# A change to a kernel

A Trainium2 kernel in raw Bass. Each change is traced through the code before it is run; then its result is given, and at the end why.

## The inputs

From the reference program:

~~~python
kernel_name = 'mk_dlrm_tower_d1_rec_r8_6635b7'
~~~

The reference program's inputs, by name, type and shape:

~~~text
r_dense_x: float32 [2048, 128]
ids: int32 [2048, 26]
tbl_0: float32 [125000, 128]
tbl_1: float32 [1000, 128]
tbl_2: float32 [12500, 128]
tbl_3: float32 [12500, 128]
tbl_4: float32 [12500, 128]
tbl_5: float32 [1000, 128]
tbl_6: float32 [12500, 128]
tbl_7: float32 [1250, 128]
tbl_8: float32 [1000, 128]
tbl_9: float32 [12500, 128]
tbl_10: float32 [1250, 128]
tbl_11: float32 [1250, 128]
tbl_12: float32 [1000, 128]
tbl_13: float32 [1000, 128]
tbl_14: float32 [1000, 128]
tbl_15: float32 [1250, 128]
tbl_16: float32 [12500, 128]
tbl_17: float32 [12500, 128]
tbl_18: float32 [12500, 128]
tbl_19: float32 [1250, 128]
tbl_20: float32 [1250, 128]
tbl_21: float32 [1000, 128]
tbl_22: float32 [1250, 128]
tbl_23: float32 [1250, 128]
tbl_24: float32 [1000, 128]
tbl_25: float32 [1000, 128]
W_top1: float32 [479, 512]
b_top1: float32 [512]
W_top2: float32 [512, 256]
b_top2: float32 [256]
W_top3: float32 [256, 1]
~~~

## The kernel

This version passes the check below.

~~~python
from contextlib import ExitStack
import numpy as np
import concourse.bass as bass
from concourse import mybir
P = 128
B = 2048
D = 128
NF = 27
DENSE = 26
QUAD = 32
SPG = P // QUAD
GROUPS = P // SPG
TILES = B // P
BT = 4
NB = TILES // BT
SB = BT * P
ONEHOT = [1, 5, 8, 12, 13, 14, 21, 24]
GATHERED = [f for f in range(26) if f not in ONEHOT]
NG = len(GATHERED)
NO = len(ONEHOT)
OH_ROWS = 1000
OH_K = 8
OH_P = OH_ROWS // OH_K
OH_SPLIT = 112
TCH = 4
TF = (NG + TCH - 1) // TCH
GC = 4
CG = GROUPS // GC
GS = 2
IDB = 3
IR, IW = 3, 172
NS = 3
ND = 1 + NO - NS
COLUMN_OF = GATHERED + ONEHOT[NO - 1:] + ONEHOT[NO - NS:NO - 1] + [DENSE] + ONEHOT[:NO - NS]
NPAIR = NF * (NF - 1) // 2
HALF = (NF - 1) // 2
TOP = NF - HALF
PITCH = NF + HALF
ZK = 3
ZP = NPAIR // ZK
H1, H2 = 512, 256
M1, M2 = H1 // P, H2 // P
F32 = mybir.dt.float32
F32R = mybir.dt.float32r
I32 = mybir.dt.int32
ALU = mybir.AluOpType
ACT = mybir.ActivationFunctionType
JOBS = [(b, 0, SB) for b in range(NB - 1)] + [(NB - 1, 0, 2 * P), (NB - 1, 2 * P, 3 * P)]
TAIL_JOB = (NB - 1, SB - P, SB)
def pair_order():
    return [(g, (g + k) % NF) for g in range(NF) for k in range(1, HALF + 1)]
def top1_row_order():
    first = {}
    for i in range(NF):
        for j in range(i + 1, NF):
            first[(i, j)] = len(first)
    rows = []
    for a, b in pair_order():
        i, j = sorted((COLUMN_OF[a], COLUMN_OF[b]))
        rows.append(first[(i, j)])
    return rows + list(range(NPAIR, NPAIR + D))
def tile_steps(t):
    b, u = divmod(t, BT)
    last = b == NB - 1
    T = [("T", t, c) for c in range(TF)]
    G = [("G", t, c) for c in range(GC)]
    Z = [("Z", t - 1)]
    PL = [("P", t + 1)] if t + 1 < TILES else []
    O = [("O", b + 1, m) for m in range(NO)]
    def L(job):
        return [("L", job, 1, m) for m in range(M1)] + [("L", job, 2, m) for m in range(M2)] + [("L", job, 3, 0)]
    J = L(b - 1) if b else []
    N, E = L(NB - 1), L(NB)
    if t == 0:
        A = [("O", 0, m) for m in range(NO - 1)]
        S = [("S", m) for m in range(NO - 1)]
        return (S[0:4] + A[0:1] + S[4:5] + A[1:2] + S[5:6] + T[0:1] + A[2:3] + S[6:7] + T[1:2] + A[3:4] + T[2:3]
                + A[4:5] + T[3:4] + A[5:6] + T[4:5] + A[6:7] + [("P", 0)] + O[0:1] + G[0:1] + PL + G[1:2] + O[1:2] + G[2:4])
    if t == TILES - 1:
        return T[0:1] + N[4:5] + T[1:2] + N[5:6] + T[2:3] + Z + T[3:4] + N[6:7] + T[4:5] + G + E[0:4]
    if last and u == 0:
        return T[0:2] + J[0:0] + T[2:4] + Z + T[4:5] + J[0:2] + G[0:1] + PL + G[1:2] + J[2:3] + G[2:4]
    if last and u == 1:
        return T[0:2] + J[3:4] + T[2:3] + Z + T[3:5] + J[4:5] + G[0:1] + PL + G[1:2] + J[5:6] + G[2:4]
    if last:
        return T[0:2] + J[6:7] + T[2:3] + Z + T[3:5] + N[0:2] + G[0:1] + PL + G[1:2] + N[2:4] + G[2:4]
    if u == 0:
        return T[0:2] + O[0:1] + T[2:3] + Z + T[3:4] + J[0:1] + T[4:5] + O[1:2] + J[1:2] + G[0:1] + PL + G[1:4]
    if u == 1 and b == 0:
        return T[0:2] + O[2:3] + T[2:3] + Z + T[3:4] + O[3:4] + T[4:5] + G[0:1] + PL + G[1:4]
    if u == 1:
        return T[0:2] + J[2:3] + T[2:3] + O[2:3] + T[3:4] + J[3:4] + T[4:5] + Z + O[3:4] + G[0:1] + PL + G[1:4]
    if u == 2:
        return T[0:2] + J[4:5] + T[2:4] + Z + O[4:5] + T[4:5] + G[0:1] + PL + G[1:2] + O[5:6] + G[2:4]
    return T[0:2] + J[5:6] + T[2:4] + Z + O[6:7] + T[4:5] + J[6:7] + O[7:8] + G[0:1] + PL + G[1:4]
def beside(step):
    return step[0] == "L" and step[1] >= NB - 2 and step[3] % 2 == 1
END = [("Z", TILES - 1), ("L", NB, 2, 0), ("L", NB, 2, 1), ("L", NB, 3, 0)]
TAIL = [("L", 1, m) for m in range(M1)] + [("L", 2, m) for m in range(M2)] + [("L", 3, 0)]
def bank_uses():
    steps = [s for t in range(TILES) for s in tile_steps(t) if s[0] in "ZL"] + END
    return [s for s in steps if not beside(s)], [s for s in steps if beside(s)]
BACK_INDEX, PROD_INDEX = [{s: i for i, s in enumerate(uses)} for uses in bank_uses()]
def onehots_of(t):
    return [s for s in tile_steps(t) if s[0] == "O" and s[1] > 0]
def ahead_of(t):
    if t + 1 == TILES or not onehots_of(t + 1):
        return 0, 0, 0, 0
    steps = [s for s in tile_steps(t) if s[0] in "GO"]
    return (0, 6, 0, 0) if steps[-3][0] == "O" else (2, 1, 2, 1)
def order_of(b, m):
    return NO * b + m - (b > 0)
NP = NO * NB - 1
def build(nc, dense_t, ids, ids_t, w1, b1, w2, b2, w3, out, tables):
    with ExitStack() as ctx:
        def sb(name, shape, dt=F32):
            return ctx.enter_context(nc.sbuf_tensor(name, shape, dt))
        def psum(name, shape):
            return ctx.enter_context(nc.psum_tensor(name, shape, F32))
        def sem(name):
            return ctx.enter_context(nc.semaphore(name))
        ct = sb("ct", [P, 2, GROUPS, SPG, QUAD])
        gat = sb("gat", [P, GS, NG, D])
        idx = sb("idx", [P, TILES, 26], I32)
        idb = sb("idb", [P, IDB, IR, IW + 1], I32)
        tab_hi = sb("tab_hi", [P, NO, OH_K, D], F32R)
        tab_lo = sb("tab_lo", [P, NO, OH_K, D], F32R)
        ring = sb("ring", [P, OH_K, IR * IW], F32R)
        oh = sb("oh", [P, 2, ND, SB])
        oh_last = sb("oh_last", [P, NS, SB])
        rowid_i = sb("rowid_i", [P, OH_K], I32)
        rowid = sb("rowid", [P, OH_K])
        ident = sb("ident", [P, P])
        z1 = sb("z1", [P, GROUPS, NF])
        z2 = sb("z2", [P, NF, PITCH])
        zc = sb("zc", [P, NPAIR])
        zt = sb("zt", [P, ZK, SB])
        w1z = sb("w1z", [P, ZK, H1])
        w1d = sb("w1d", [P, H1])
        w2s = sb("w2s", [P, M1, H2])
        w3s = sb("w3s", [P, M2])
        b1s = sb("b1s", [P, M1])
        b2s = sb("b2s", [P, M2])
        h1 = sb("h1", [P, M1, SB])
        h2 = sb("h2", [P, M2, SB])
        front = psum("front", [P, 2, TCH, P])
        prod = psum("prod", [P, SB])
        gram = psum("gram", [P, 4, SB])
        back = psum("back", [P, SB])
        tail_banks = [front[:, i, :, :].rearrange("p f s -> p (f s)") for i in range(2)]
        tail_banks += [gram[:, i, :] for i in range(4)]
        tail_banks += [front[:, 0, 1:TCH, :].rearrange("p f s -> p (f s)")]
        ids_in = sem("ids_in")
        id_rows_in = sem("id_rows_in")
        rows_ready = sem("rows_ready")
        spread = sem("spread")
        spread_copied = sem("spread_copied")
        ids_rest_in = sem("ids_rest_in")
        dense_in = [sem(f"dense_in{i}") for i in range(2)]
        gathered = [[sem(f"gathered{i}_{c}") for c in range(TF)] for i in range(GS)]
        idb_in = [sem(f"idb_in{i}") for i in range(IDB)]
        table_in = [sem(f"table_in{m}") for m in range(NO)]
        weights_in = sem("weights_in")
        rowid_made = sem("rowid_made")
        ident_zeroed = sem("ident_zeroed")
        ident_ready = sem("ident_ready")
        rowid_ready = sem("rowid_ready")
        pads_ready = sem("pads_ready")
        hi_ready = sem("hi_ready")
        lo_ready = sem("lo_ready")
        transposed = sem("transposed")
        front_free = sem("front_free")
        built = sem("built")
        used = sem("used")
        prod_free = sem("prod_free")
        placed = sem("placed")
        gram_done = sem("gram_done")
        gram_act = sem("gram_act")
        gram_dve = sem("gram_dve")
        z1_turned = sem("z1_turned")
        z2_wrapped = sem("z2_wrapped")
        pairs_ready = sem("pairs_ready")
        back_done = sem("back_done")
        back_free = sem("back_free")
        beside_done = sem("beside_done")
        tail_done = sem("tail_done")
        tail_free = sem("tail_free")
        y_ready = sem("y_ready")
        y_out = sem("y_out")
        def fill_columns(c):
            return range(c * TCH, min((c + 1) * TCH, NG))
        def extra(t, c):
            return 1 if t < BT and c == TF - 1 else 0
        def extra_rows(t):
            return oh_last[:, 0, t * D:(t + 1) * D]
        def gathers_landed(t, c):
            return sum(len(fill_columns(c)) + extra(i, c) for i in range(t % GS, t + 1, GS))
        def raw_table(m):
            if m < 2:
                return gat[0:OH_P, GS - 1, m * OH_K:(m + 1) * OH_K, :].rearrange("p i d -> p (i d)")
            if m < 5:
                return oh[0:OH_P, 1, 2 * (m - 2):2 * (m - 1), :].rearrange("p e s -> p (e s)")
            if m < 7:
                return h1[0:OH_P, 2 * (m - 5):2 * (m - 4), :].rearrange("p m s -> p (m s)")
            return zt[0:OH_P, 0:2, :].rearrange("p k s -> p (k s)")
        id_rows = idb[0:NO, 0, :, :].rearrange("p r c -> p (r c)")[:, 0:SB]
        id_rows_f = tab_lo[0:NO, NO - 1, 0:BT, :].rearrange("p k s -> p (k s)")
        pick_row = tab_hi[0:NO, NO - 1, :, :]
        ids_homes = [h2[:, 0, :], h2[:, 1, :], zt[:, 2, :]]
        def spread_ids(m):
            return gram[:, m % 4, :]
        def gram_bank(n):
            return gram[:, n % 4, 0:CG * 2 * NF].rearrange("p (i f) -> p i f", f=2 * NF)
        def products_home(b, m):
            return oh[:, b % 2, 1 + m, :] if m < NO - NS else oh_last[:, (m + 1 - (NO - NS)) % NS, :]
        yrow = h1[0:1, 0, :]
        block = ctx.enter_context(nc.Block())
        @block.sync
        def _(sp):
            def load_idb(n):
                b, m = divmod(n + 1, NO)
                if n >= NO - 1 + IDB:
                    sp.wait_ge(built, OH_K * (n - IDB + 1))
                src = ids_t[m:m + 1, b * IR * IW:(b + 1) * IR * IW].rearrange("a (r c) -> a r c", r=IR)
                sp.dma_start(idb[:, n % IDB, :, 0:IW], src.to_broadcast([P, IR, IW])).then_inc(idb_in[n % IDB], 16)
            def load_dense(b):
                sp.dma_start(oh[:, b % 2, 0, :], dense_t[:, b * SB:(b + 1) * SB]).then_inc(dense_in[b % 2], 16)
            def store(job, columns):
                b, lo, hi = columns
                sp.wait_ge(y_ready, job + 1)
                sp.dma_start(out[b * SB + lo:b * SB + hi, :].rearrange("s a -> a s"), yrow[0:1, lo:hi]
                             ).then_inc(y_out, 16)
            sp.dma_start(idx[:, 0, :], ids[:, 0:26]).then_inc(ids_in, 16)
            sp.dma_start(id_rows, ids_t[:, 0:SB]).then_inc(id_rows_in, 16)
            for m in range(NO):
                src = tables[ONEHOT[m]].rearrange("(p k) d -> p (k d)", k=OH_K)
                for lo, hi in ((0, OH_SPLIT), (OH_SPLIT, OH_P)):
                    sp.dma_start(raw_table(m)[lo:hi, :], src[lo:hi, :]).then_inc(table_in[m], 16)
                if m == 1:
                    sp.dma_start(idx[:, 1:TILES, :], ids[:, 26:].rearrange("p (t f) -> p t f", f=26)
                                 ).then_inc(ids_rest_in, 16)
            sp.wait_ge(rows_ready, 2)
            for n in range(NO - 1, NO - 1 + IDB):
                load_idb(n)
            load_dense(0)
            sp.dma_start(w1z[0:ZP, :, :], w1[0:NPAIR, :].rearrange("(k p) n -> p k n", p=ZP)).then_inc(weights_in, 16)
            sp.dma_start(w1d[:, :], w1[NPAIR:NPAIR + D, :]).then_inc(weights_in, 16)
            sp.dma_start(w2s[:, :, :], w2.rearrange("(k p) n -> p k n", p=P)).then_inc(weights_in, 16)
            with nc.allow_non_contiguous_dma(reason="small vectors, one element per partition"):
                sp.dma_start(w3s[:, :], w3.rearrange("(k p) n -> p (k n)", p=P)).then_inc(weights_in, 16)
                sp.dma_start(b1s[:, :], b1.rearrange("(k p) -> p k", p=P)).then_inc(weights_in, 16)
                sp.dma_start(b2s[:, :], b2.rearrange("(k p) -> p k", p=P)).then_inc(weights_in, 16)
            sp.wait_ge(lo_ready, NO)
            load_dense(1)
            for b in range(NB):
                for m in range(NO):
                    if order_of(b + 1, m) + IDB < NP:
                        load_idb(order_of(b + 1, m) + IDB)
                    if m == 2 and 2 <= b + 1 < NB:
                        sp.wait_ge(back_done, BACK_INDEX[("L", b - 1, 1, M1 - 1)] + 1)
                        sp.wait_ge(placed, BT * b)
                        load_dense(b + 1)
                if b > 0:
                    store(b - 1, JOBS[b - 1])
            for job in range(NB - 1, len(JOBS)):
                store(job, JOBS[job])
            store(len(JOBS), TAIL_JOB)
            sp.wait_ge(y_out, 16 * (len(JOBS) + 1))
        @block.gpsimd
        def _(pool):
            def gather(t):
                if t == GS - 1:
                    pool.wait_ge(lo_ready, 2)
                    pool.nop(nofuse=True)
                if t >= GS:
                    pool.wait_ge(transposed, TF * (t - GS + 1))
                    pool.nop(nofuse=True)
                for c in range(TF):
                    for i in fill_columns(c):
                        f = GATHERED[i]
                        nc.gpsimd.indirect_dma_start(
                            out=gat[:, t % GS, i, :], out_offset=None, in_=tables[f][:, :],
                            in_offset=bass.IndirectOffsetOnAxis(ap=idx[:, t, f:f + 1], axis=0),
                        ).then_inc(gathered[t % GS][c], 16)
                if t < BT:
                    f = ONEHOT[NO - 1]
                    nc.gpsimd.indirect_dma_start(
                        out=extra_rows(t), out_offset=None, in_=tables[f][:, :],
                        in_offset=bass.IndirectOffsetOnAxis(ap=idx[:, t, f:f + 1], axis=0),
                    ).then_inc(gathered[t % GS][TF - 1], 16)
            nc.gpsimd.iota(rowid_i[:, :], pattern=[[1, OH_K]], base=0, channel_multiplier=OH_K).then_inc(rowid_made, 1)
            nc.gpsimd.memset(ident[:, :], 0.0).then_inc(ident_zeroed, 1)
            pool.wait_ge(ident_zeroed, 1)
            nc.gpsimd.affine_select(out=ident[:, :], in_=ident[:, :], compare_op=ALU.not_equal, fill=1.0, base=0,
                                    pattern=[[-1, P]], channel_multiplier=1).then_inc(ident_ready, 1)
            nc.gpsimd.memset(ct[:, :, :, :, NF:QUAD], 0.0).then_inc(pads_ready, 1)
            pool.wait_ge(ids_in, 16)
            pool.nop(nofuse=True)
            gather(0)
            pool.wait_ge(ids_rest_in, 16)
            pool.nop(nofuse=True)
            for t in range(1, TILES):
                gather(t)
        @block.tensor
        def _(pe):
            def transpose_fill(t, c):
                cols = fill_columns(c)
                pe.wait_ge(gathered[t % GS][c], 16 * gathers_landed(t, c))
                if TF * t + c >= 2:
                    pe.wait_ge(front_free, TF * t + c - 1)
                for n, col in enumerate(cols):
                    ins = nc.tensor.transpose(front[:, (TF * t + c) % 2, n, :], gat[:, t % GS, col, :], ident[:, :])
                if extra(t, c):
                    ins = nc.tensor.transpose(front[:, (TF * t + c) % 2, len(cols), :], extra_rows(t), ident[:, :])
                ins.then_inc(transposed, 1)
            def onehot_products(b, m):
                n = order_of(b, m)
                if n == 0:
                    pe.wait_ge(hi_ready, 1)
                    for k in range(OH_K):
                        pe.wait_ge(built, k + 1)
                        nc.tensor.matmul(prod[:, :], tab_hi[0:OH_P, m, k, :], ring[0:OH_P, k, 0:SB],
                                         start=(k == 0), stop=False)
                    pe.wait_ge(lo_ready, 1)
                    for k in range(OH_K):
                        nc.tensor.matmul(prod[:, :], tab_lo[0:OH_P, m, k, :], ring[0:OH_P, k, 0:SB],
                                         start=False, stop=(k == OH_K - 1)).then_inc(used, 1)
                    return
                if b == 0 or (b, m) == (1, NO - 1):
                    pe.wait_ge(hi_ready, m + 1)
                    pe.wait_ge(lo_ready, m + 1)
                if n > 0:
                    pe.wait_ge(prod_free, n)
                for k in range(OH_K):
                    pe.wait_ge(built, OH_K * n + k + 1)
                    nc.tensor.matmul(prod[:, :], tab_hi[0:OH_P, m, k, :], ring[0:OH_P, k, 0:SB],
                                     start=(k == 0), stop=False)
                    nc.tensor.matmul(prod[:, :], tab_lo[0:OH_P, m, k, :], ring[0:OH_P, k, 0:SB],
                                     start=False, stop=(k == OH_K - 1)).then_inc(used, 1)
            def spread_field(m):
                if m == 0:
                    pe.wait_ge(rows_ready, 2)
                if m >= 4:
                    pe.wait_ge(spread_copied, m - 3)
                nc.tensor.matmul(spread_ids(m), pick_row[:, m, :], id_rows_f, start=True, stop=True).then_inc(spread, 1)
            def gram_chunk(t, c):
                n = GC * t + c
                if n < 4:
                    pe.wait_ge(spread_copied, NO - 1)
                if c == 0:
                    pe.wait_ge(front_free, TF * (t + 1))
                    pe.wait_ge(placed, t + 1)
                    if t == 0:
                        pe.wait_ge(pads_ready, 1)
                if n >= 4:
                    pe.wait_ge(gram_act, n - 3)
                    pe.wait_ge(gram_dve, n - 3)
                for i in range(CG):
                    for h in range(2):
                        two = ct[:, t % 2, c * CG + i, 2 * h:2 * h + 2, :]
                        ins = nc.tensor.matmul(gram_bank(n)[64 * h:64 * (h + 1), i, :].rearrange("p (j f) -> p j f", j=2),
                                               two.rearrange("p j f -> p (j f)"), two[:, :, 0:NF], start=True, stop=True)
                ins.then_inc(gram_done, 1)
            def bank_clear(step):
                if step in PROD_INDEX:
                    pe.wait_ge(prod_free, NP + PROD_INDEX[step])
                elif BACK_INDEX[step] > 0:
                    pe.wait_ge(back_free, BACK_INDEX[step])
            def inputs_ready(job, n):
                if n == 1:
                    b, _, hi = JOBS[job]
                    pe.wait_ge(back_free, BACK_INDEX[("Z", BT * b + hi // P - 1)] + 1)
                    return
                for m in range((M1, M2)[n - 2]):
                    step = ("L", job, n - 1, m)
                    if step in PROD_INDEX:
                        pe.wait_ge(prod_free, NP + PROD_INDEX[step] + 1)
                    else:
                        pe.wait_ge(back_free, BACK_INDEX[step] + 1)
            def turn_pairs(t):
                pe.wait_ge(pairs_ready, t + 1)
                bank_clear(("Z", t))
                for k in range(ZK):
                    ins = nc.tensor.transpose(back[0:ZP, k * P:(k + 1) * P], zc[:, k * ZP:(k + 1) * ZP], ident[:, :])
                ins.then_inc(back_done, 1)
            def layer_block(bank, columns, n, m):
                b, lo, hi = columns
                units = slice(m * P, (m + 1) * P)
                dst = bank[:, 0:hi - lo]
                if n == 1:
                    nc.tensor.matmul(dst, w1d[:, units], oh[:, b % 2, 0, lo:hi], start=True, stop=False)
                    for k in range(ZK):
                        ins = nc.tensor.matmul(dst, w1z[0:ZP, k, units], zt[0:ZP, k, lo:hi],
                                               start=False, stop=(k == ZK - 1))
                elif n == 2:
                    for k in range(M1):
                        ins = nc.tensor.matmul(dst, w2s[:, k, units], h1[:, k, lo:hi], start=(k == 0), stop=(k == M1 - 1))
                else:
                    for k in range(M2):
                        for j in range((hi - lo) // P):
                            ins = nc.tensor.matmul(bank[QUAD * j:QUAD * j + 1, 0:P], w3s[:, k:k + 1],
                                                   h2[:, k, lo + j * P:lo + (j + 1) * P],
                                                   start=(k == 0), stop=(k == M2 - 1))
                return ins
            def layer_step(job, n, m):
                if (job, n, m) == (0, 1, 0):
                    pe.wait_ge(weights_in, 16 * 6)
                bank_clear(("L", job, n, m))
                if m == 0:
                    inputs_ready(job, n)
                if beside(("L", job, n, m)):
                    layer_block(prod, JOBS[job], n, m).then_inc(beside_done, 1)
                else:
                    layer_block(back, JOBS[job], n, m).then_inc(back_done, 1)
            pe.wait_ge(ident_ready, 1)
            for t in range(TILES):
                for kind, *q in tile_steps(t):
                    if kind == "T":
                        transpose_fill(*q)
                    elif kind == "S":
                        spread_field(*q)
                    elif kind == "O":
                        onehot_products(*q)
                    elif kind == "G":
                        gram_chunk(*q)
                    elif kind == "Z":
                        turn_pairs(*q)
                    elif kind == "L":
                        layer_step(*q)
            turn_pairs(TILES - 1)
            layer_step(NB, 2, 0)
            layer_step(NB, 2, 1)
            pe.wait_ge(back_free, BACK_INDEX[("Z", TILES - 1)] + 1)
            for i, (_, n, m) in enumerate(TAIL):
                if (n, m) == (2, 0):
                    layer_step(NB, 3, 0)
                if n > 1:
                    pe.wait_ge(tail_free, M1 if n == 2 else M1 + M2)
                layer_block(tail_banks[i], TAIL_JOB, n, m).then_inc(tail_done, 1)
        @block.scalar
        def _(act):
            def split_high(m):
                act.wait_ge(table_in[m], 32)
                nc.scalar.copy(tab_hi[0:OH_P, m, :, :].rearrange("p k d -> p (k d)"), raw_table(m)).then_inc(hi_ready, 1)
            def copy_products(b, m):
                n = order_of(b, m)
                act.wait_ge(used, OH_K * (n + 1))
                if (b, m) == (1, 0):
                    act.wait_ge(lo_ready, NO - 1)
                if b > 0 and m == NO - NS:
                    act.wait_ge(placed, BT * b)
                nc.scalar.copy(products_home(b, m), prod[:, :]).then_inc(prod_free, 1)
            def place_columns(t):
                b, u = divmod(t, BT)
                if u == 0:
                    act.wait_ge(prod_free, order_of(b + 1, 0))
                    act.wait_ge(dense_in[b % 2], 16 * (b // 2 + 1))
                if t >= 2:
                    act.wait_ge(gram_done, GC * (t - 1))
                src = oh[:, b % 2, :, u * P:(u + 1) * P].rearrange("p e (j g) -> p e j g", j=SPG)
                nc.scalar.copy(ct[:, t % 2, :, :, NG + NS:NF].rearrange("p g j e -> p e j g"), src)
                first = 1 if b == 0 else 0
                src = oh_last[:, first:NS, u * P:(u + 1) * P].rearrange("p e (j g) -> p e j g", j=SPG)
                nc.scalar.copy(ct[:, t % 2, :, :, NG + first:NG + NS].rearrange("p g j e -> p e j g"), src
                               ).then_inc(placed, 1)
            def copy_fill(t, c):
                act.wait_ge(transposed, TF * t + c + 1)
                cols = fill_columns(c)
                n = len(cols) + extra(t, c)
                src = front[:, (TF * t + c) % 2, 0:n, :].rearrange("p f (j g) -> p f j g", j=SPG)
                nc.scalar.copy(ct[:, t % 2, :, :, cols.start:cols.start + n].rearrange("p g j f -> p f j g"), src
                               ).then_inc(front_free, 1)
            def copy_gram(t, c):
                act.wait_ge(gram_done, GC * t + c + 1)
                if c == 0 and t > 0:
                    act.wait_ge(z1_turned, t)
                for j in (0, 1):
                    ins = nc.scalar.copy(z1[QUAD * j:QUAD * (j + 1), c * CG:(c + 1) * CG, :],
                                         gram_bank(GC * t + c)[QUAD * j:QUAD * (j + 1), :, NF * (j % 2):NF * (j % 2 + 1)])
                ins.then_inc(gram_act, 1)
            def copy_pairs(t):
                u = t % BT
                if t == 0:
                    act.wait_ge(lo_ready, NO)
                act.wait_ge(back_done, BACK_INDEX[("Z", t)] + 1)
                nc.scalar.copy(zt[0:ZP, :, u * P:(u + 1) * P], back[0:ZP, 0:ZK * P].rearrange("p (k s) -> p k s", k=ZK)
                               ).then_inc(back_free, 1)
            def finish_block(bank, columns, job, n, m, free):
                _, lo, hi = columns
                if n < 3:
                    h, bias = ((h1, b1s), (h2, b2s))[n - 1]
                    if (n, m) == (1, 0) and 0 < job < NB:
                        act.wait_ge(y_out, 16 * job)
                    nc.scalar.activation(h[:, m, lo:hi], bank[:, 0:hi - lo], ACT.Relu, bias=bias[:, m:m + 1]
                                         ).then_inc(free, 1)
                else:
                    for j in range((hi - lo) // P):
                        ins = nc.scalar.copy(yrow[0:1, lo + j * P:lo + (j + 1) * P], bank[QUAD * j:QUAD * j + 1, 0:P])
                    ins.then_inc(y_ready, 1)
                    if free is not tail_free:
                        act.wait_ge(y_ready, job + 1)
                        act.nop(nofuse=True).then_inc(free, 1)
            def finish_step(job, n, m):
                if (job, n, m) == (0, 1, 0):
                    act.wait_ge(weights_in, 16 * 6)
                if beside(("L", job, n, m)):
                    act.wait_ge(beside_done, PROD_INDEX[("L", job, n, m)] + 1)
                    finish_block(prod, JOBS[job], job, n, m, prod_free)
                else:
                    act.wait_ge(back_done, BACK_INDEX[("L", job, n, m)] + 1)
                    finish_block(back, JOBS[job], job, n, m, back_free)
            def copy_spread(m):
                act.wait_ge(spread, m + 1)
                if m >= 3:
                    act.wait_ge(built, OH_K * (m - 2))
                nc.scalar.copy(ids_homes[m % 3], spread_ids(m)).then_inc(spread_copied, 1)
            for m in range(3):
                copy_spread(m)
            split_high(0)
            split_high(1)
            for t in range(TILES):
                for kind, *q in tile_steps(t):
                    if kind == "T":
                        copy_fill(*q)
                    elif kind == "O":
                        if q[0] == 0 and q[1] + 2 < NO - 1:
                            split_high(q[1] + 2)
                        copy_products(*q)
                        if q[0] == 0 and q[1] + 3 < NO - 1:
                            copy_spread(q[1] + 3)
                        if tuple(q) == (0, NO - 2):
                            split_high(NO - 1)
                    elif kind == "P":
                        place_columns(*q)
                    elif kind == "G":
                        copy_gram(*q)
                    elif kind == "Z":
                        copy_pairs(*q)
                    elif kind == "L":
                        finish_step(*q)
            copy_pairs(TILES - 1)
            finish_step(NB, 2, 0)
            finish_step(NB, 2, 1)
            for i, (_, n, m) in enumerate(TAIL):
                if (n, m) == (2, 0):
                    finish_step(NB, 3, 0)
                act.wait_ge(tail_done, i + 1)
                finish_block(tail_banks[i], TAIL_JOB, len(JOBS), n, m, tail_free)
        @block.vector
        def _(dve):
            def split_low(m):
                dve.wait_ge(hi_ready, m + 1)
                nc.vector.tensor_sub(tab_lo[0:OH_P, m, :, :].rearrange("p k d -> p (k d)"), raw_table(m),
                                     tab_hi[0:OH_P, m, :, :].rearrange("p k d -> p (k d)")).then_inc(lo_ready, 1)
            def build_chunk(b, m, k):
                n = order_of(b, m)
                if b == 0:
                    if k == 0:
                        dve.wait_ge(spread_copied, m + 1)
                    if n > 0:
                        dve.wait_ge(used, OH_K * (n - 1) + k + 1)
                    nc.vector.tensor_scalar(ring[0:OH_P, k, 0:SB], ids_homes[m % 3][0:OH_P, :], rowid[0:OH_P, k:k + 1], None,
                                            ALU.is_equal).then_inc(built, 1)
                    return
                if k == 0:
                    dve.wait_ge(idb_in[n % IDB], 16 * ((n - (NO - 1)) // IDB + 1))
                dve.wait_ge(used, OH_K * (n - 1) + k + 1)
                nc.vector.tensor_scalar(ring[0:OH_P, k, :], idb[0:OH_P, n % IDB, :, 0:IW], rowid[0:OH_P, k:k + 1], None,
                                        ALU.is_equal).then_inc(built, 1)
            def copy_gram(t, c):
                dve.wait_ge(gram_done, GC * t + c + 1)
                if c == 0 and t > 0:
                    dve.wait_ge(z1_turned, t)
                for j in (2, 3):
                    ins = nc.vector.tensor_copy(z1[QUAD * j:QUAD * (j + 1), c * CG:(c + 1) * CG, :],
                                                gram_bank(GC * t + c)[QUAD * j:QUAD * (j + 1), :, NF * (j % 2):NF * (j % 2 + 1)])
                ins.then_inc(gram_dve, 1)
            def pick_pairs(t):
                dve.wait_ge(gram_act, GC * (t + 1))
                dve.wait_ge(gram_dve, GC * (t + 1))
                if t > 0:
                    dve.wait_ge(pairs_ready, t)
                nc.vector.transpose(z2[:, :, 0:QUAD], z1[:, :, :].rearrange("p g f -> p f g")).then_inc(z1_turned, 1)
                dve.wait_ge(z1_turned, t + 1)
                nc.vector.tensor_copy(z2[:, TOP:NF, NF:PITCH], z2[:, TOP:NF, 0:HALF]).then_inc(z2_wrapped, 1)
                if t > 0:
                    dve.wait_ge(back_done, BACK_INDEX[("Z", t - 1)] + 1)
                nc.vector.tensor_copy(zc[:, 0:TOP * HALF].rearrange("p (g k) -> p g k", k=HALF), windows(z2, 0, TOP))
                dve.wait_ge(z2_wrapped, t + 1)
                nc.vector.tensor_copy(zc[:, TOP * HALF:NPAIR].rearrange("p (g k) -> p g k", k=HALF),
                                      windows(z2, TOP, HALF)).then_inc(pairs_ready, 1)
            dve.wait_ge(rowid_made, 1)
            nc.vector.tensor_copy(rowid[:, :], rowid_i[:, :]).then_inc(rowid_ready, 1)
            dve.wait_ge(rowid_ready, 1)
            dve.wait_ge(ident_ready, 1)
            nc.vector.tensor_copy(pick_row, ident[0:NO, 0:NO].unsqueeze(2).to_broadcast([NO, NO, P])).then_inc(rows_ready, 1)
            dve.wait_ge(id_rows_in, 16)
            nc.vector.tensor_copy(id_rows_f, id_rows).then_inc(rows_ready, 1)
            def build(field, lo, hi):
                _, b, m = field
                for k in range(lo, hi):
                    build_chunk(b, m, k)
            build(("O", 0, 0), 0, OH_K)
            split_low(0)
            for m in range(1, NO - 1):
                split_low(m)
                build(("O", 0, m), 0, OH_K)
            made = 0
            for t in range(TILES):
                fields = onehots_of(t)
                if t > 0 and not (t % BT == 0 and fields):
                    pick_pairs(t - 1)
                if fields:
                    build(fields[0], made, OH_K)
                if t > 0 and t % BT == 0 and fields:
                    pick_pairs(t - 1)
                if t == 0:
                    split_low(NO - 1)
                for field in fields[1:]:
                    build(field, 0, OH_K)
                made = 0
                for c in range(GC):
                    copy_gram(t, c)
                    if ahead_of(t)[c]:
                        build(onehots_of(t + 1)[0], made, made + ahead_of(t)[c])
                    made += ahead_of(t)[c]
            pick_pairs(TILES - 1)
def windows(z2, row, n):
    flat = z2[:, :, :].rearrange("p g f -> p (g f)")
    start = row * PITCH + row + 1
    rows = flat[:, start:start + (n - 1) * (PITCH + 1) + HALF]
    return bass.AP(tensor=rows.tensor, offset=rows.offset, ap=[list(rows.ap[0]), [PITCH + 1, n], [1, HALF]])
def kernel(**inputs):
    import concourse.bacc as bacc
    from concourse.bass_utils import run_bass_kernel_spmd as run
    nc = bacc.Bacc("TRN2", target_bir_lowering=False, num_devices=1)
    laid = {
        "dense_t": np.asarray(inputs["r_dense_x"]).T,
        "ids": np.asarray(inputs["ids"]).reshape(TILES, P, 26).transpose(1, 0, 2).reshape(P, TILES * 26),
        "ids_t": np.pad(np.asarray(inputs["ids"]).T[ONEHOT].reshape(NO, NB, SB), ((0, 0), (0, 0), (0, IR * IW - SB))
                        ).reshape(NO, NB * IR * IW),
        "w1": np.asarray(inputs["W_top1"])[top1_row_order()],
        "b1": inputs["b_top1"],
        "w2": inputs["W_top2"],
        "b2": inputs["b_top2"],
        "w3": inputs["W_top3"],
    }
    for f in range(26):
        laid[f"tbl_{f}"] = inputs[f"tbl_{f}"]
    arrays, aps = {}, {}
    for name, a in laid.items():
        a = np.ascontiguousarray(a)
        arrays["in_" + name] = a
        aps[name] = nc.dram_tensor("in_" + name, a.shape, mybir.dt.from_np(a.dtype), kind="ExternalInput").ap()
    out = nc.dram_tensor("out_y", (B, 1), F32, kind="ExternalOutput").ap()
    tables = [aps.pop(f"tbl_{f}") for f in range(26)]
    build(nc, out=out, tables=tables, **aps)
    r = run(nc, [arrays], core_ids=[0])
    return r.results[0]["out_y"]
~~~

## The check

Each version is built for the chip and then run in the instruction-level simulator with its race detector on. The run must end, and the outputs must be finite and agree with the reference within bounds. A version can fail by a data race, a semaphore race, a deadlock, NaN or inf, wrong values, a read of memory that it has not written, or a refusal by the build. The simulator fills memory that was never written with NaN and refuses most reads of bytes that still belong to an earlier tile.

## Change 1, to the kernel above

~~~diff
--- before.py
+++ after.py
@@ -14,7 +14,7 @@
 BT = 4
 NB = TILES // BT
 SB = BT * P
-ONEHOT = [1, 5, 8, 12, 13, 14, 21, 24]
+ONEHOT = [1, 5, 8, 12, 13, 14, 21, 24, 25]
 GATHERED = [f for f in range(26) if f not in ONEHOT]
 NG = len(GATHERED)
 NO = len(ONEHOT)
@@ -29,9 +29,11 @@
 GS = 2
 IDB = 3
 IR, IW = 3, 172
-NS = 3
+NS = 4
+NX = 2
+NA = NO - NX
 ND = 1 + NO - NS
-COLUMN_OF = GATHERED + ONEHOT[NO - 1:] + ONEHOT[NO - NS:NO - 1] + [DENSE] + ONEHOT[:NO - NS]
+COLUMN_OF = GATHERED + ONEHOT[NA:] + ONEHOT[NO - NS:NA] + [DENSE] + ONEHOT[:NO - NS]
 NPAIR = NF * (NF - 1) // 2
 HALF = (NF - 1) // 2
 TOP = NF - HALF
@@ -72,8 +74,8 @@
     J = L(b - 1) if b else []
     N, E = L(NB - 1), L(NB)
     if t == 0:
-        A = [("O", 0, m) for m in range(NO - 1)]
-        S = [("S", m) for m in range(NO - 1)]
+        A = [("O", 0, m) for m in range(NA)]
+        S = [("S", m) for m in range(NA)]
         return (S[0:4] + A[0:1] + S[4:5] + A[1:2] + S[5:6] + T[0:1] + A[2:3] + S[6:7] + T[1:2] + A[3:4] + T[2:3]
                 + A[4:5] + T[3:4] + A[5:6] + T[4:5] + A[6:7] + [("P", 0)] + O[0:1] + G[0:1] + PL + G[1:2] + O[1:2] + G[2:4])
     if t == TILES - 1:
@@ -92,7 +94,7 @@
         return T[0:2] + J[2:3] + T[2:3] + O[2:3] + T[3:4] + J[3:4] + T[4:5] + Z + O[3:4] + G[0:1] + PL + G[1:4]
     if u == 2:
         return T[0:2] + J[4:5] + T[2:4] + Z + O[4:5] + T[4:5] + G[0:1] + PL + G[1:2] + O[5:6] + G[2:4]
-    return T[0:2] + J[5:6] + T[2:4] + Z + O[6:7] + T[4:5] + J[6:7] + O[7:8] + G[0:1] + PL + G[1:4]
+    return T[0:2] + J[5:6] + T[2:3] + O[6:7] + T[3:4] + Z + O[7:8] + T[4:5] + J[6:7] + O[8:9] + G[0:1] + PL + G[1:4]
 def beside(step):
     return step[0] == "L" and step[1] >= NB - 2 and step[3] % 2 == 1
 END = [("Z", TILES - 1), ("L", NB, 2, 0), ("L", NB, 2, 1), ("L", NB, 3, 0)]
@@ -109,8 +111,8 @@
     steps = [s for s in tile_steps(t) if s[0] in "GO"]
     return (0, 6, 0, 0) if steps[-3][0] == "O" else (2, 1, 2, 1)
 def order_of(b, m):
-    return NO * b + m - (b > 0)
-NP = NO * NB - 1
+    return NO * b + m - NX * (b > 0)
+NP = NO * NB - NX
 def build(nc, dense_t, ids, ids_t, w1, b1, w2, b2, w3, out, tables):
     with ExitStack() as ctx:
         def sb(name, shape, dt=F32):
@@ -121,7 +123,7 @@
             return ctx.enter_context(nc.semaphore(name))
         ct = sb("ct", [P, 2, GROUPS, SPG, QUAD])
         gat = sb("gat", [P, GS, NG, D])
-        idx = sb("idx", [P, TILES, 26], I32)
+        idx = sb("idx", [P, TILES, NG + NX], I32)
         idb = sb("idb", [P, IDB, IR, IW + 1], I32)
         tab_hi = sb("tab_hi", [P, NO, OH_K, D], F32R)
         tab_lo = sb("tab_lo", [P, NO, OH_K, D], F32R)
@@ -131,9 +133,10 @@
         rowid_i = sb("rowid_i", [P, OH_K], I32)
         rowid = sb("rowid", [P, OH_K])
         ident = sb("ident", [P, P])
-        z1 = sb("z1", [P, GROUPS, NF])
+        z1_flat = sb("z1", [P, GROUPS * NF])
+        z1 = z1_flat[:, :].rearrange("p (g f) -> p g f", f=NF)
+        zc = z1_flat[:, 0:NPAIR]
         z2 = sb("z2", [P, NF, PITCH])
-        zc = sb("zc", [P, NPAIR])
         zt = sb("zt", [P, ZK, SB])
         w1z = sb("w1z", [P, ZK, H1])
         w1d = sb("w1d", [P, H1])
@@ -190,9 +193,9 @@
         def fill_columns(c):
             return range(c * TCH, min((c + 1) * TCH, NG))
         def extra(t, c):
-            return 1 if t < BT and c == TF - 1 else 0
-        def extra_rows(t):
-            return oh_last[:, 0, t * D:(t + 1) * D]
+            return NX if t < BT and c == TF - 1 else 0
+        def extra_rows(t, e):
+            return oh_last[:, e, t * D:(t + 1) * D]
         def gathers_landed(t, c):
             return sum(len(fill_columns(c)) + extra(i, c) for i in range(t % GS, t + 1, GS))
         def raw_table(m):
@@ -200,26 +203,28 @@
                 return gat[0:OH_P, GS - 1, m * OH_K:(m + 1) * OH_K, :].rearrange("p i d -> p (i d)")
             if m < 5:
                 return oh[0:OH_P, 1, 2 * (m - 2):2 * (m - 1), :].rearrange("p e s -> p (e s)")
-            if m < 7:
-                return h1[0:OH_P, 2 * (m - 5):2 * (m - 4), :].rearrange("p m s -> p (m s)")
+            if m < 6:
+                return ct[0:OH_P, 1, 0:OH_K, :, :].rearrange("p g j f -> p (g j f)")
+            if m < 8:
+                return h1[0:OH_P, 2 * (m - 6):2 * (m - 5), :].rearrange("p m s -> p (m s)")
             return zt[0:OH_P, 0:2, :].rearrange("p k s -> p (k s)")
-        id_rows = idb[0:NO, 0, :, :].rearrange("p r c -> p (r c)")[:, 0:SB]
-        id_rows_f = tab_lo[0:NO, NO - 1, 0:BT, :].rearrange("p k s -> p (k s)")
-        pick_row = tab_hi[0:NO, NO - 1, :, :]
+        id_rows = idb[0:NA, 0, :, :].rearrange("p r c -> p (r c)")[:, 0:SB]
+        id_rows_f = tab_lo[0:NA, NO - 1, 0:BT, :].rearrange("p k s -> p (k s)")
+        pick_row = tab_hi[0:NA, NO - 1, 0:NA, :]
         ids_homes = [h2[:, 0, :], h2[:, 1, :], zt[:, 2, :]]
         def spread_ids(m):
             return gram[:, m % 4, :]
         def gram_bank(n):
             return gram[:, n % 4, 0:CG * 2 * NF].rearrange("p (i f) -> p i f", f=2 * NF)
         def products_home(b, m):
-            return oh[:, b % 2, 1 + m, :] if m < NO - NS else oh_last[:, (m + 1 - (NO - NS)) % NS, :]
+            return oh[:, b % 2, 1 + m, :] if m < NO - NS else oh_last[:, (m + NX - (NO - NS)) % NS, :]
         yrow = h1[0:1, 0, :]
         block = ctx.enter_context(nc.Block())
         @block.sync
         def _(sp):
             def load_idb(n):
-                b, m = divmod(n + 1, NO)
-                if n >= NO - 1 + IDB:
+                b, m = divmod(n + NX, NO)
+                if n >= NA + IDB:
                     sp.wait_ge(built, OH_K * (n - IDB + 1))
                 src = ids_t[m:m + 1, b * IR * IW:(b + 1) * IR * IW].rearrange("a (r c) -> a r c", r=IR)
                 sp.dma_start(idb[:, n % IDB, :, 0:IW], src.to_broadcast([P, IR, IW])).then_inc(idb_in[n % IDB], 16)
@@ -230,17 +235,17 @@
                 sp.wait_ge(y_ready, job + 1)
                 sp.dma_start(out[b * SB + lo:b * SB + hi, :].rearrange("s a -> a s"), yrow[0:1, lo:hi]
                              ).then_inc(y_out, 16)
-            sp.dma_start(idx[:, 0, :], ids[:, 0:26]).then_inc(ids_in, 16)
-            sp.dma_start(id_rows, ids_t[:, 0:SB]).then_inc(id_rows_in, 16)
+            sp.dma_start(idx[:, 0, :], ids[:, 0:NG + NX]).then_inc(ids_in, 16)
+            sp.dma_start(id_rows, ids_t[0:NA, 0:SB]).then_inc(id_rows_in, 16)
             for m in range(NO):
                 src = tables[ONEHOT[m]].rearrange("(p k) d -> p (k d)", k=OH_K)
                 for lo, hi in ((0, OH_SPLIT), (OH_SPLIT, OH_P)):
                     sp.dma_start(raw_table(m)[lo:hi, :], src[lo:hi, :]).then_inc(table_in[m], 16)
                 if m == 1:
-                    sp.dma_start(idx[:, 1:TILES, :], ids[:, 26:].rearrange("p (t f) -> p t f", f=26)
+                    sp.dma_start(idx[:, 1:TILES, :], ids[:, NG + NX:].rearrange("p (t f) -> p t f", f=NG + NX)
                                  ).then_inc(ids_rest_in, 16)
             sp.wait_ge(rows_ready, 2)
-            for n in range(NO - 1, NO - 1 + IDB):
+            for n in range(NA, NA + IDB):
                 load_idb(n)
             load_dense(0)
             sp.dma_start(w1z[0:ZP, :, :], w1[0:NPAIR, :].rearrange("(k p) n -> p k n", p=ZP)).then_inc(weights_in, 16)
@@ -277,17 +282,16 @@
                     pool.nop(nofuse=True)
                 for c in range(TF):
                     for i in fill_columns(c):
-                        f = GATHERED[i]
                         nc.gpsimd.indirect_dma_start(
-                            out=gat[:, t % GS, i, :], out_offset=None, in_=tables[f][:, :],
-                            in_offset=bass.IndirectOffsetOnAxis(ap=idx[:, t, f:f + 1], axis=0),
+                            out=gat[:, t % GS, i, :], out_offset=None, in_=tables[GATHERED[i]][:, :],
+                            in_offset=bass.IndirectOffsetOnAxis(ap=idx[:, t, i:i + 1], axis=0),
                         ).then_inc(gathered[t % GS][c], 16)
                 if t < BT:
-                    f = ONEHOT[NO - 1]
-                    nc.gpsimd.indirect_dma_start(
-                        out=extra_rows(t), out_offset=None, in_=tables[f][:, :],
-                        in_offset=bass.IndirectOffsetOnAxis(ap=idx[:, t, f:f + 1], axis=0),
-                    ).then_inc(gathered[t % GS][TF - 1], 16)
+                    for e, f in enumerate(ONEHOT[NA:]):
+                        nc.gpsimd.indirect_dma_start(
+                            out=extra_rows(t, e), out_offset=None, in_=tables[f][:, :],
+                            in_offset=bass.IndirectOffsetOnAxis(ap=idx[:, t, NG + e:NG + e + 1], axis=0),
+                        ).then_inc(gathered[t % GS][TF - 1], 16)
             nc.gpsimd.iota(rowid_i[:, :], pattern=[[1, OH_K]], base=0, channel_multiplier=OH_K).then_inc(rowid_made, 1)
             nc.gpsimd.memset(ident[:, :], 0.0).then_inc(ident_zeroed, 1)
             pool.wait_ge(ident_zeroed, 1)
@@ -310,8 +314,8 @@
                     pe.wait_ge(front_free, TF * t + c - 1)
                 for n, col in enumerate(cols):
                     ins = nc.tensor.transpose(front[:, (TF * t + c) % 2, n, :], gat[:, t % GS, col, :], ident[:, :])
-                if extra(t, c):
-                    ins = nc.tensor.transpose(front[:, (TF * t + c) % 2, len(cols), :], extra_rows(t), ident[:, :])
+                for e in range(extra(t, c)):
+                    ins = nc.tensor.transpose(front[:, (TF * t + c) % 2, len(cols) + e, :], extra_rows(t, e), ident[:, :])
                 ins.then_inc(transposed, 1)
             def onehot_products(b, m):
                 n = order_of(b, m)
@@ -326,7 +330,7 @@
                         nc.tensor.matmul(prod[:, :], tab_lo[0:OH_P, m, k, :], ring[0:OH_P, k, 0:SB],
                                          start=False, stop=(k == OH_K - 1)).then_inc(used, 1)
                     return
-                if b == 0 or (b, m) == (1, NO - 1):
+                if b == 0 or (b == 1 and m >= NA):
                     pe.wait_ge(hi_ready, m + 1)
                     pe.wait_ge(lo_ready, m + 1)
                 if n > 0:
@@ -346,7 +350,7 @@
             def gram_chunk(t, c):
                 n = GC * t + c
                 if n < 4:
-                    pe.wait_ge(spread_copied, NO - 1)
+                    pe.wait_ge(spread_copied, NA)
                 if c == 0:
                     pe.wait_ge(front_free, TF * (t + 1))
                     pe.wait_ge(placed, t + 1)
@@ -446,7 +450,7 @@
                 n = order_of(b, m)
                 act.wait_ge(used, OH_K * (n + 1))
                 if (b, m) == (1, 0):
-                    act.wait_ge(lo_ready, NO - 1)
+                    act.wait_ge(lo_ready, 5)
                 if b > 0 and m == NO - NS:
                     act.wait_ge(placed, BT * b)
                 nc.scalar.copy(products_home(b, m), prod[:, :]).then_inc(prod_free, 1)
@@ -455,11 +459,13 @@
                 if u == 0:
                     act.wait_ge(prod_free, order_of(b + 1, 0))
                     act.wait_ge(dense_in[b % 2], 16 * (b // 2 + 1))
+                if t == 1:
+                    act.wait_ge(lo_ready, 6)
                 if t >= 2:
                     act.wait_ge(gram_done, GC * (t - 1))
                 src = oh[:, b % 2, :, u * P:(u + 1) * P].rearrange("p e (j g) -> p e j g", j=SPG)
                 nc.scalar.copy(ct[:, t % 2, :, :, NG + NS:NF].rearrange("p g j e -> p e j g"), src)
-                first = 1 if b == 0 else 0
+                first = NX if b == 0 else 0
                 src = oh_last[:, first:NS, u * P:(u + 1) * P].rearrange("p e (j g) -> p e j g", j=SPG)
                 nc.scalar.copy(ct[:, t % 2, :, :, NG + first:NG + NS].rearrange("p g j e -> p e j g"), src
                                ).then_inc(placed, 1)
@@ -523,13 +529,14 @@
                     if kind == "T":
                         copy_fill(*q)
                     elif kind == "O":
-                        if q[0] == 0 and q[1] + 2 < NO - 1:
+                        if q[0] == 0 and q[1] + 2 < NA:
                             split_high(q[1] + 2)
                         copy_products(*q)
-                        if q[0] == 0 and q[1] + 3 < NO - 1:
+                        if q[0] == 0 and q[1] + 3 < NA:
                             copy_spread(q[1] + 3)
-                        if tuple(q) == (0, NO - 2):
-                            split_high(NO - 1)
+                        if tuple(q) == (0, NA - 1):
+                            for m in range(NA, NO):
+                                split_high(m)
                     elif kind == "P":
                         place_columns(*q)
                     elif kind == "G":
@@ -563,7 +570,7 @@
                                             ALU.is_equal).then_inc(built, 1)
                     return
                 if k == 0:
-                    dve.wait_ge(idb_in[n % IDB], 16 * ((n - (NO - 1)) // IDB + 1))
+                    dve.wait_ge(idb_in[n % IDB], 16 * ((n - NA) // IDB + 1))
                 dve.wait_ge(used, OH_K * (n - 1) + k + 1)
                 nc.vector.tensor_scalar(ring[0:OH_P, k, :], idb[0:OH_P, n % IDB, :, 0:IW], rowid[0:OH_P, k:k + 1], None,
                                         ALU.is_equal).then_inc(built, 1)
@@ -593,7 +600,7 @@
             nc.vector.tensor_copy(rowid[:, :], rowid_i[:, :]).then_inc(rowid_ready, 1)
             dve.wait_ge(rowid_ready, 1)
             dve.wait_ge(ident_ready, 1)
-            nc.vector.tensor_copy(pick_row, ident[0:NO, 0:NO].unsqueeze(2).to_broadcast([NO, NO, P])).then_inc(rows_ready, 1)
+            nc.vector.tensor_copy(pick_row, ident[0:NA, 0:NA].unsqueeze(2).to_broadcast([NA, NA, P])).then_inc(rows_ready, 1)
             dve.wait_ge(id_rows_in, 16)
             nc.vector.tensor_copy(id_rows_f, id_rows).then_inc(rows_ready, 1)
             def build(field, lo, hi):
@@ -602,7 +609,7 @@
                     build_chunk(b, m, k)
             build(("O", 0, 0), 0, OH_K)
             split_low(0)
-            for m in range(1, NO - 1):
+            for m in range(1, NA):
                 split_low(m)
                 build(("O", 0, m), 0, OH_K)
             made = 0
@@ -615,7 +622,8 @@
                 if t > 0 and t % BT == 0 and fields:
                     pick_pairs(t - 1)
                 if t == 0:
-                    split_low(NO - 1)
+                    for m in range(NA, NO):
+                        split_low(m)
                 for field in fields[1:]:
                     build(field, 0, OH_K)
                 made = 0
@@ -633,10 +641,10 @@
 def kernel(**inputs):
     import concourse.bacc as bacc
     from concourse.bass_utils import run_bass_kernel_spmd as run
-    nc = bacc.Bacc("TRN2", target_bir_lowering=False, num_devices=1)
+    nc = bacc.Bacc("TRN2", target_bir_lowering=False, num_devices=1, dynamic_dma_scratch_size=8192)
     laid = {
         "dense_t": np.asarray(inputs["r_dense_x"]).T,
-        "ids": np.asarray(inputs["ids"]).reshape(TILES, P, 26).transpose(1, 0, 2).reshape(P, TILES * 26),
+        "ids": np.asarray(inputs["ids"])[:, GATHERED + ONEHOT[NA:]].reshape(TILES, P, NG + NX).transpose(1, 0, 2).reshape(P, -1),
         "ids_t": np.pad(np.asarray(inputs["ids"]).T[ONEHOT].reshape(NO, NB, SB), ((0, 0), (0, 0), (0, IR * IW - SB))
                         ).reshape(NO, NB * IR * IW),
         "w1": np.asarray(inputs["W_top1"])[top1_row_order()],
~~~

### Trace

1. The diff in order.
 - ONEHOT gains 25: NO=9, NG=17, NS=4, NX=2, NA=7, ND=6. COLUMN_OF and the `S`/`A` lists follow.
 - The u==3 step order moves O6 and O7 forward and adds O8.
 - `order_of` and NP shift by NX.
 - `idx` shrinks to 19 columns per tile.
 - `zc` becomes a view of z1's first 351 columns.
 - `extra` and `extra_rows` cover two fields in `oh_last` slots 0 and 1.
 - `raw_table(5)` moves to `ct[0:OH_P, 1, 0:OH_K]`; h1 serves m 6 and 7.
 - `id_rows`, `id_rows_f` and `pick_row` shrink to 7 rows.
 - `products_home` rotates modulo 4.
 - Loads, gathers, PE/ACT/DVE waits and the split loops are renumbered. `lo_ready` waits of 5 and 6 appear.
 - Scratch is set to 8192 and host `ids` is repacked.

2. Columns and shapes. GATHERED has 17 fields and TF=5; the last fill has column 16 plus two extras, 3 of TCH=4 slots. `products_home` sends m 0..4 to oh entries 1..5, and m 5,6,7,8 to oh_last slots 2,3,0,1. COLUMN_OF puts ONEHOT[7:] at 17,18, ONEHOT[5:7] at 19,20, dense at 21 and ONEHOT[:5] at 22..26. The copies to `NG:NG+NS` and `NG+NS:NF` match this. For block 0, `first = NX` leaves 17,18 to the fill. The mapping is consistent.

3. Space, in bytes per partition. ct 32768, gat 17408, idx 1216, idb 6228, the two tabs 73728, ring 16512, oh 24576, oh_last 8192, rowids 64, ident 512, z1 3456, z2 4320, zt 6144, w1z 6144, w1d 2048, w2s 4096, small vectors 32, h1 8192, h2 4096. The sum is 219732. The SBUF page of the Trainium skill gives 224 KiB active on trn2 (229376); less the 8192 scratch leaves about 221,000. It fits with about 1,200 to spare.

4. Product numbering. `order_of(0,6)`=6, `order_of(1,0)`=7, `order_of(3,8)`=34; NP=34, and b=3 is the last block, so n=9*3+8-2=33 is the last and NP=34 counts 0..33. (The value 34 just written is corrected to 33.) `load_idb(7)` gives divmod(9,9)=(1,0), the right field. The `idb_in` wait for n=7 is 16 and for n=10 is 32. These agree.

5. Does aliasing zc with z1 let a gram copy overwrite pairs still being transposed? `pick_pairs(t)` waits `z1_turned` t+1 before the zc copies, so the turn has finished reading z1. The next z1 writer, `copy_gram(t+1,0)`, waits `gram_done` GC*(t+1)+1. In every `tile_steps` branch Z(t) stands before G(t+1,0) on PE, and `turn_pairs(t)` waits `pairs_ready` t+1. The TensorE page of the Trainium skill says matmuls complete in program order, so that gram completion follows the zc transposes. ACT also passes `copy_pairs(t)`, with its `back_done` wait, first. This alias is ordered.

6. `raw_table(5)`: 8 groups × 4 × 32 = 1024 floats, which equals OH_K*D. It covers the whole QUAD of ct buffer 1, columns 27..31 included. SP issues the load with no wait after the earlier loads. What else writes those bytes? Pool runs `nc.gpsimd.memset(ct[:, :, :, :, NF:QUAD], 0.0).then_inc(pads_ready, 1)`, covering buffer 1, groups 0..7, columns 27..31 on all partitions. Before it Pool waits only on `ident_zeroed`. SP waits on nothing before the table loop; `pads_ready` is waited by PE alone, in `gram_chunk(0,0)`. So the DMA write and the memset touch the same bytes of partitions 0..124 in either order. If the memset lands second, table 12+ data (field 13) would lose 5 of every 32 values; otherwise the pads hold table data. Nothing orders the two writes.

7. Does ACT at least order its reads of that region? `split_high(5)` waits `table_in[5]` 32, with no wait for `pads_ready`. So that read is also unordered with the memset. Likewise `split_low(5)` waits only `hi_ready`. The placement into buffer 1 is guarded by `if t == 1: act.wait_ge(lo_ready, 6)`. `copy_fill(1,c)` comes later in ACT order, so that side is closed, while the memset side remains open.

8. u==3 order, t=3, b=0. The list is T0,T1,T2,O6,T3,Z,O7,T4,O8,G (J is empty). T4 of tile 3 transposes `extra_rows(3,0)` = `oh_last[:, 0, 384:512]`. O7 sends its products to slot (7+2-5)%4=0, all 512 columns. ACT's `copy_products(1,7)` waits `used` 8*(14+1)=120 and, since m is not 5, nothing more; the earlier `placed` 4 wait at m=5 does not reach T4 of tile 3. PE issues `transpose_fill(3,4)` after the O7 matmuls, waiting `gathered[1][4]` and `front_free` 18, which is fill (3,2). That does not include the ACT copy. So the ACT write of slot 0 and the PE read of its last quarter are unordered. The gather of tile 3 into the same rows is not waited by ACT either. In the earlier order O7 stood after T4, and its `used` count followed the transpose. O8 writes slot 1 after T4, which is ordered.

9. Remaining places. Gather counts: `gathers_landed(3,4)` = 3+3 = 6, so 96; this matches one regular and two extra gathers for tiles 1 and 3. `copy_products(1,0)` with `lo_ready` 5 protects oh buffer 1 raw tables 2..4. h1 raw tables 6,7 and zt raw table 8 are covered by DVE's split_low 6,7,8 and `copy_pairs(0)`'s `lo_ready` 9. h1 is first written in job 0, which runs among block 1's tiles, later on ACT than that. DVE at t=0 builds O(1,0) and then splits 7 and 8, while PE needs them only at O(1,7). At t=3 DVE picks pairs before the builds, so O6 ahead of Z forms no cycle.

10. Weighing. Two unordered overlaps exist on every schedule: the Pool pad memset against the field 13 table DMA in ct buffer 1 at the start, and the (1,7) product copy against the tile 3 extra gather and transpose in oh_last slot 0. Wrong numbers could follow from either, but the race detector should meet the ct overlap first. No build refusal or deadlock appears in the lines, so a data race is the forecast.

Verdict before the run: it fails with a data race (chance of passing: 3 in 100).

### Result

The version failed with a data race.

~~~text
RaceCondition: Single-core race (core 0)
WRITE(ct) without proper synchronization with prior op WRITE(ct) which is Pool instruction #9, but this WRITE is only synchronized with Pool instructions through #4. The current op is SDMA packets on HWDGE queue of SP (qSPDynamicHW) engines 0,1,2,3,4,5,6,7,8,9,10,11,12,13,14,15 (#13 on engine 0).
Prior Instruction I-161 :  PL Memset out=[dt.float32@ct_set+27:[[8192, 128], [32, 256], [1, 5]]] mode=Const constant=0  update:S[pads_ready]++1
Current Instruction I-65 :  SP DMACopy out=[dt.float32@ct_set+4096:[[8192, 112], [1, 1024]]] in=[dt.float32@in_tbl_14_set:[[1024, 112], [1, 1024]]] queue=qSPDynamicHW mode=Copy oob_is_err=True cce_op=AluOpType.bypass single_packet=False ant_dge_precooked=True  update:S[table_in5]+=16
~~~

## Trying a fix

Step 6 found it: Pool #9 is the `pads_ready` memset; SP's copy of `in_tbl_14_set`, counted by `table_in5`, overwrites its columns 27 to 31. Waiting before that DMA supplies the order and keeps the alias. Step 8's slot 0 race is mended too: O7 moves behind T4.

~~~diff
--- before.py
+++ after.py
@@ -95,5 +95,5 @@
     if u == 2:
         return T[0:2] + J[4:5] + T[2:4] + Z + O[4:5] + T[4:5] + G[0:1] + PL + G[1:2] + O[5:6] + G[2:4]
-    return T[0:2] + J[5:6] + T[2:3] + O[6:7] + T[3:4] + Z + O[7:8] + T[4:5] + J[6:7] + O[8:9] + G[0:1] + PL + G[1:4]
+    return T[0:2] + J[5:6] + T[2:3] + O[6:7] + T[3:4] + Z + T[4:5] + O[7:8] + J[6:7] + O[8:9] + G[0:1] + PL + G[1:4]
 def beside(step):
     return step[0] == "L" and step[1] >= NB - 2 and step[3] % 2 == 1
@@ -239,4 +239,6 @@
             sp.dma_start(id_rows, ids_t[0:NA, 0:SB]).then_inc(id_rows_in, 16)
             for m in range(NO):
+                if m == 5:
+                    sp.wait_ge(pads_ready, 1)
                 src = tables[ONEHOT[m]].rearrange("(p k) d -> p (k d)", k=OH_K)
                 for lo, hi in ((0, OH_SPLIT), (OH_SPLIT, OH_P)):
~~~

Pool reaches the memset without waiting on SP, so the new wait cannot cycle. Table values left in the pads reach only gram rows and columns 27 to 31, which `windows` never picks, and partitions 125 to 127 stay zero. With T4 first, `used` 120 also covers the transpose of slot 0. Field and bank orders are unchanged. The residual risk is another race in the rotated buffers or the 8192-byte scratch. Chance of passing: 85 in 100.

The patched version passed the check.

The run confirms that both edits together pass; neither was tested alone, and the version was not run on a chip. The patch cures both faults. It gives up the overlap of the table 5 load, and of SP's loads behind it, with Pool's set-up, and O7's place ahead of T4. The forecast's "gram rows and columns 27 to 31" is wrong: `two[:, :, 0:NF]` leaves pads out of the columns. `windows` does read columns 27 up of `z2`, but there the wrap copy has replaced them.

## Why change 1 failed

Two writes of the same bytes by a Pool instruction and by a DMA that SP issues, as here, need an order between them, by one semaphore wait or a chain of waits. The code and the message show none. Before the change that table sat in h1, which the memset never touches. A copy into a buffer likewise needs its last reader behind it: O7 formerly stood after T4.

On a chip, a memset landing after the DMA and before the split reads would zero 5 of every 32 table values. The other order only leaves table data in pads that no pair window reads. Harm is possible, not run.

The trace in hindsight. The forecast was right, and step 6 decided it. Step 6 says "table 12+ data (field 13)" and step 10 repeats "field 13": `ONEHOT[5]` is 14.

Step 8's second fault holds by the code, though no message shows it. The patched version does not have it. Because that version passes, it supports the zc alias, the space sum and the renumbering in the simulator.

To carry over. When a staging load is moved into another buffer, list every writer of those exact bytes, start-up memsets of padding columns included, and find the wait, or the chain of waits, between each and the load. When a product step moves ahead of a transpose, check whether its copy overwrites that transpose's source.
